# A change to a kernel

A Trainium2 kernel in Tile for eight cores. Each change is traced through the code before it is run; then its result is given, and at the end why.

## The inputs

From the reference program:

~~~python
kernel_name = 'mk_decoder_postln_d1_seqx_r4_b1d858'
~~~

The reference program's inputs, by name, type and shape, before any split over the cores:

~~~text
x: bfloat16 [4, 512, 512]
ctx_1024: bfloat16 [4, 512, 256]
L0_attn_W_in: bfloat16 [512, 2048]
L0_attn_conv_kernel: bfloat16 [1024, 1, 4]
L0_attn_conv_bias: bfloat16 [1024]
L0_attn_W_x: bfloat16 [1024, 160]
L0_attn_W_dt: bfloat16 [128, 1024]
L0_attn_b_dt: bfloat16 [1024]
L0_attn_W_out: bfloat16 [1024, 512]
L0_attn_A_log: bfloat16 [1024, 16]
L0_attn_D: bfloat16 [1024]
L0_xattn_Wq: bfloat16 [128, 256]
L0_xattn_bq: bfloat16 [128]
L0_xattn_Wk: bfloat16 [128, 256]
L0_xattn_bk: bfloat16 [128]
L0_ffn_weight: bfloat16 [512, 512]
L0_ffn_bias: bfloat16 [512]
~~~

## The kernel

This version passes the check below. Lines that stand in the diff are not repeated here, as marked.

~~~python
import numpy as np
from concourse import mybir
import concourse.bass as bass
from concourse.replica_groups import CoreAddress, logical_to_physical_core_id, get_dma_mask_from_physical
A = mybir.AluOpType
F = mybir.ActivationFunctionType
AX = mybir.AxisListType
POOL = mybir.EngineType.Pool
BF = mybir.dt.bfloat16
F32 = mybir.dt.float32
MAGIC = 12582912.0
BIG = 1e30
def input_shard_spec():
    return {
        "x": (("core_a", "core_b"), None, None),
        "ctx_1024": (("core_a", "core_b"), None, None),
        "L0_attn_conv_kernel": ("hbm", None, None),
        "L0_attn_conv_bias": ("hbm",),
        "L0_attn_W_x": ("hbm", None),
        "L0_attn_W_dt": (None, "hbm"),
        "L0_attn_b_dt": ("hbm",),
        "L0_attn_W_out": ("hbm", None),
        "L0_attn_A_log": ("hbm", None),
        "L0_attn_D": ("hbm",),
    }
def route(arm, target_rank):
    base = arm.logical - arm.logical % 8
    me = logical_to_physical_core_id(arm.logical, arm.node_id_4)
    to = logical_to_physical_core_id(base + target_rank, arm.node_id_4)
    peer = CoreAddress.from_physical(to)
    return dict(pid=peer.pnc, routing_id=peer.rid), get_dma_mask_from_physical(me, to)
def low(mask, n):
    out = c = 0
    for b in range(16):
        if mask >> b & 1 and c < n:
            out |= 1 << b
            c += 1
    return out
def kernel(tc, ins, outs):
    nc = tc.nc
# ... lines 41 to 54 stand in the diff
        W = ins["L0_attn_W_in"].rearrange("(k p) (g e) -> p k g e", p=128, g=2)
        S.dma_start(out=x_rows[:, 0:2, :], in_=X[:, 0:2, :])
        pid = SP.partition_id()
        half = pid % 2
        SP.dma_start(out=w_in[:, :, 0, :], in_=W[:, :, 0, bass.ds(half * 512, 512)])
        ck = cp.tile([128, 4, 4], BF, name="ck")
        S.dma_start(out=ck[:], in_=ins["L0_attn_conv_kernel"].rearrange("(p j) o k -> p j (o k)", j=4))
        cb = cp.tile([128, 4], BF, name="cb")
        S.dma_start(out=cb[:], in_=ins["L0_attn_conv_bias"].rearrange("(p j) -> p j", j=4))
        w_x = cp.tile([128, 4, 160], BF, name="w_x")
        S.dma_start(out=w_x[:], in_=ins["L0_attn_W_x"].rearrange("(p j) d -> p j d", j=4))
        SP.dma_start(out=x_rows[:, 2:4, :], in_=X[:, 2:4, :])
        SP.dma_start(out=w_in[:, :, 1, :], in_=W[:, :, 1, bass.ds(half * 512, 512)])
        w_dt = cp.tile([128, 512], BF, name="w_dt")
        SP.dma_start(out=w_dt[:], in_=ins["L0_attn_W_dt"][:, :])
        bdt = cp.tile([1, 512], BF, name="bdt")
        SP.dma_start(out=bdt[:], in_=ins["L0_attn_b_dt"].rearrange("(o e) -> o e", o=1))
        alog = cp.tile([128, 4, 16], BF, name="alog")
# ... lines 73 to 78 stand in the diff
        SP.dma_start(out=c_sb[:], in_=ctx[0].rearrange("(a p) c -> p a c", p=128))
        wq = cp.tile([128, 2, 256], BF, name="wq")
        SP.dma_start(out=wq[:, 0, :], in_=ins["L0_xattn_Wq"][:, :])
        SP.dma_start(out=wq[:, 1, :], in_=ins["L0_xattn_Wk"][:, :])
# ... lines 83 to 105 stand in the diff
        rbc = [cp.tile([32, 256], BF, name=f"rbc{t}") for t in range(2)]
# ... lines 107 to 179 stand in the diff
            u = [cp.tile([128, 4, 2, 128], BF, name=f"u{t}") for t in range(2)]
            uT = [cp.tile([128, 4, 128], BF, name=f"uT{t}") for t in range(2)]
            Be = [cp.tile([128, 16, 128], BF, name=f"Be{t}") for t in range(2)]
            Cb = [cp.tile([128, 2, 16, 128], BF, name=f"Cb{t}") for t in range(2)]
            dB = [cp.tile([128, 16, 128], BF, name=f"dB{t}") for t in range(2)]
# ... lines 185 to 191 stand in the diff
                    SP.dma_start(out=bc_d[th][0], in_=bcs[th][0:16, 0:128])
                    SP.dma_start(out=Be[th][:].rearrange("p n k -> p (n k)"),
# ... lines 194 to 355 stand in the diff
                V.tensor_scalar(xs[:], xm[:], 1.0 / 127.0, 1e-12, A.mult, A.max)
                xi = wp.tile([128, 1], F32, name="xi")
                V.reciprocal(xi[:], xs[:])
                xf = wp.tile([128, 512], F32, name="xf", tag="fB", bufs=1)
                V.tensor_scalar(xf[:], x2[:], xi[:, 0:1], MAGIC, A.mult, A.add)
                xq = wp.tile([128, 512], BF, name="xq", tag="bA", bufs=1)
# ... lines 362 to 456 stand in the diff
~~~

## The check

Each version is built for the chip and then run in the instruction-level simulator with its race detector on. The run must end, and the outputs must be finite and agree with the reference within bounds. A version can fail by a data race, a semaphore race, a deadlock, NaN or inf, wrong values, a read of memory that it has not written, or a refusal by the build. The simulator fills memory that was never written with NaN and refuses most reads of bytes that still belong to an earlier tile. Tile gives a tile its slot at its first write; tiles of one tag take their slots in the order in which the code first writes them, while other ready work may be reordered; a deadlock over slots is found when the kernel is built.

## Change 1, to the kernel above

~~~diff
--- before.py
+++ after.py
@@ -41,14 +41,18 @@
     V, S, G, T, SP = nc.vector, nc.scalar, nc.gpsimd, nc.tensor, nc.sync
     x, ctx = ins["x"], ins["ctx_1024"]
     NJ, NN = 4, 16
-    def pin(i):
-        return tc.keep_in_program_order(i)
+    ET = mybir.EngineType
     with tc.sbuf_pool(name="cst", bufs=1) as cp, tc.sbuf_pool(name="wrk", bufs=2) as wp, \
-            tc.psum_pool(name="ps", bufs=1) as pp, tc.tile_pool(name="dr", bufs=1, space=bass.MemoryType.DRAM) as dp:
-        def ps_d1(dt=F32, n=1024):
-            return pp.tile([128, n], dt, name="d1", tag="d1", bufs=2)
-        def ps1(tag, dt=F32, n=512):
-            return pp.tile([128, n], dt, name=tag, tag=tag)
+            tc.psum_pool(name="ps", bufs=1) as pp, tc.tile_pool(name="dr", bufs=1, space=bass.MemoryType.DRAM) as dp, \
+            tc.manual_schedule(engines={ET.PE, ET.DVE, ET.Activation, ET.Pool}):
+        def ps_d1():
+            return pp.tile([128, 512], F32, name="d1", tag="d1", bufs=3)
+        def ps_gen(dt=F32, n=512):
+            return pp.tile([128, n], dt, name="gen", tag="gen", bufs=2)
+        def ps_yp():
+            return pp.tile([128, 512], F32, name="yp", tag="yp")
+        def ps_op():
+            return pp.tile([128, 2, 512], F32, name="op", tag="op")
         x_rows = cp.tile([128, 4, 512], BF, name="x_rows", tag="sxr")
         w_in = cp.tile([128, 4, 2, 512], BF, name="w_in", tag="swin")
         X = x[0].rearrange("(a p) h -> p a h", p=128)
@@ -73,6 +77,8 @@
         SP.dma_start(out=alog[:], in_=ins["L0_attn_A_log"].rearrange("(p j) n -> p j n", j=4))
         dvec = cp.tile([128, 4], BF, name="dvec")
         SP.dma_start(out=dvec[:], in_=ins["L0_attn_D"].rearrange("(p j) -> p j", j=4))
+        fw = cp.tile([128, 4, 512], BF, name="fw")
+        SP.dma_start(out=fw[:], in_=ins["L0_ffn_weight"].rearrange("(a p) d -> p a d", p=128))
         w_out = cp.tile([128, 4, 512], BF, name="w_out")
         SP.dma_start(out=w_out[:], in_=ins["L0_attn_W_out"].rearrange("(p j) h -> p j h", j=4))
         c_sb = cp.tile([128, 4, 256], BF, name="c_sb")
@@ -83,23 +89,33 @@
         bqk = cp.tile([128, 2], BF, name="bqk")
         SP.dma_start(out=bqk[:, 0:1], in_=ins["L0_xattn_bq"].rearrange("(p o) -> p o", o=1))
         SP.dma_start(out=bqk[:, 1:2], in_=ins["L0_xattn_bk"].rearrange("(p o) -> p o", o=1))
-        fw = cp.tile([128, 4, 512], BF, name="fw")
-        SP.dma_start(out=fw[:], in_=ins["L0_ffn_weight"].rearrange("(a p) d -> p a d", p=128))
         fb = cp.tile([128, 512], BF, name="fb")
-        SP.dma_start(out=fb[:], in_=ins["L0_ffn_bias"][:].partition_broadcast(128))
         x_res = cp.tile([128, 2, 512], BF, name="x_res")
         XR = x[0].rearrange("(f k a) h -> k f a h", f=2, a=2)
-        for th in range(2):
-            SP.dma_start(out=x_res[:, th, :], in_=XR[:, th, bass.ds(half, 1), :].rearrange("k o h -> k (o h)"))
+        def late_loads():
+            SP.dma_start(out=fb[:], in_=ins["L0_ffn_bias"][:].partition_broadcast(128))
+            for th in range(2):
+                SP.dma_start(out=x_res[:, th, :], in_=XR[:, th, bass.ds(half, 1), :].rearrange("k o h -> k (o h)"))
         idn = cp.tile([128, 128], BF, name="idn")
         G.memset(idn[:], 0.0)
         G.affine_select(out=idn[:], in_=idn[:], compare_op=A.not_equal, fill=1.0, base=0,
                         pattern=[[-1, 128]], channel_multiplier=1)
+        onb = cp.tile([128, 128], BF, name="onb")
+        V.memset(onb[:], 1.0)
+        hid_w = cp.tile([128, 512], BF, name="hid_w")
+        V.memset(hid_w[:], 0.0)
         eps = cp.tile([128, 1], F32, name="eps")
         V.memset(eps[:], 1e-5)
         ones = cp.tile([1, 256], BF, name="ones")
         V.memset(ones[:], 1.0)
-        gat = [nc.dram_tensor(f"gat{a}", [128, 8, 512], BF) for a in range(2)]
+        hid = cp.tile([128, 4, 516], BF, name="hid", tag="shid")
+        V.memset(hid[:, :, 0:3], 0.0)
+        mag = cp.tile([128, 1], F32, name="mag")
+        V.memset(mag[:], MAGIC)
+        hV = V.partition_id() % 2
+        S.preload_act_table_set("silu_and_others")
+        hA = S.partition_id() % 2
+        gat = [cp.tile([128, 8, 512], BF, name=f"gat{a}") for a in range(2)]
         pdt = [cp.tile([128, 256], BF, name=f"pdt{t}") for t in range(2)]
         rdt = [cp.tile([128, 256], BF, name=f"rdt{t}") for t in range(2)]
         pbc = [cp.tile([32, 256], BF, name=f"pbc{t}") for t in range(2)]
@@ -107,73 +123,89 @@
         pyo = [cp.tile([128, 512], BF, name=f"pyo{t}") for t in range(2)]
         ryo = [cp.tile([128, 512], BF, name=f"ryo{t}") for t in range(2)]
         rcv = [t[:] for t in rdt + rbc + ryo + gat]
+        def junk(n, cols=128):
+            w = ps_gen()
+            for _ in range(n):
+                T.matmul(w[:, 0:cols], onb[:], hid_w[:, 0:cols], start=True, stop=True)
         with tc.collective(replica_groups=[list(range(8))], shared_outs=rcv, sems=6) as cc:
+            junk(18)
             xT = cp.tile([128, 4, 512], BF, name="xT", tag="sxT")
             def x_transposes(th):
                 for kk in range(2):
-                    pt = ps_d1(BF, 2048)
+                    pt = ps_gen(BF, 1024)
                     ptv = pt[:, 0:512].rearrange("p (k c) -> p k c", k=2)
                     for k in range(2):
                         for a in range(2):
-                            T.transpose(ptv[:, k, a * 128:a * 128 + 128], x_rows[:, th * 2 + a, (kk * 2 + k) * 128:(kk * 2 + k) * 128 + 128], idn[:])
+                            T.transpose(ptv[:, k, a * 128:a * 128 + 128],
+                                        x_rows[:, th * 2 + a, (kk * 2 + k) * 128:(kk * 2 + k) * 128 + 128], idn[:])
                     dst = xT[:, kk * 2:kk * 2 + 2, th * 256:th * 256 + 256]
                     if kk:
                         V.tensor_copy(dst, ptv)
                     else:
-                        pin(S.activation(dst, ptv, F.Copy))
+                        S.activation(dst, ptv, F.Copy)
             x_transposes(0)
+            junk(12)
             diag = cp.tile([128, 4, 5, 128], BF, name="diag")
-            for j in range(NJ):
-                for k in range(4):
-                    G.tensor_scalar(diag[:, j, k, :], idn[:], ck[:, j, k:k + 1], None, A.mult)
             cbf = cp.tile([128, 4], F32, name="cbf")
             V.tensor_copy(cbf[:], cb[:])
+            def diags(j):
+                for k in range(4):
+                    V.tensor_scalar(diag[:, j, k, :], idn[:], ck[:, j, k:k + 1], None, A.mult)
+            diags(0)
+            diags(1)
             hs = cp.tile([128, 4, 2, 2, 128], BF, name="hs")
-            hid = cp.tile([128, 4, 516], BF, name="hid", tag="shid")
-            V.memset(hid[:, :, 0:3], 0.0)
             Wh = w_in[:, :, 0, :].rearrange("p k (e j) -> p k j e", j=4)
             Wg = w_in[:, :, 1, :].rearrange("p k (e j) -> p k j e", j=4)
-            def head(th):
-                dt_ps = ps1("gen")
-                bc_ps = ps1("yp")
+            def head(th, fill=None):
+                xb_ps = ps_yp()
                 t0 = th * 256
-                op = pp.tile([128, 2, 512], F32, name="op", tag="op")
-                for j in range(NJ):
-                    hp = op[:, j % 2, 0:256]
-                    for k in range(4):
-                        T.matmul(hp, Wh[:, k, j, :], xT[:, k, t0:t0 + 256], start=(k == 0), stop=(k == 3))
-                    V.tensor_copy(hid[:, j, 3 + t0:259 + t0], hp)
-                    vp = ps_d1()
-                    for k in range(4):
-                        T.matmul(vp[:, 0:256], diag[:, j, k, :], hid[:, j, t0 + k:t0 + k + 256], start=(k == 0), stop=(k == 3))
-                    pin(S.activation(hs[:, j, th].rearrange("p a k -> p k a"), vp[:, 0:256].rearrange("p (k a) -> p k a", a=2),
-                                     F.Silu, bias=cbf[:, j:j + 1]))
+                op = ps_op()
+                def wx(j):
                     hsj = hs[:, j, th].rearrange("p a k -> p (a k)")
-                    T.matmul(dt_ps[:, 0:256], w_x[:, j, 0:128], hsj, start=(j == 0), stop=(j == NJ - 1))
-                    T.matmul(bc_ps[0:32, 0:256], w_x[:, j, 128:160], hsj, start=(j == 0), stop=(j == NJ - 1))
-                V.tensor_copy(pbc[th][:], bc_ps[0:32, 0:256])
-                V.tensor_copy(pdt[th][:], dt_ps[:, 0:256])
+                    T.matmul(xb_ps[0:32, 256:512], w_x[:, j, 128:160], hsj, start=(j == 0), stop=(j == NJ - 1))
+                    T.matmul(xb_ps[:, 0:256], w_x[:, j, 0:128], hsj, start=(j == 0), stop=(j == NJ - 1))
+                for s in range(NJ + 2):
+                    if s < NJ:
+                        hp = op[:, s % 2, 0:256]
+                        for k in range(4):
+                            T.matmul(hp, Wh[:, k, s, :], xT[:, k, t0:t0 + 256], start=(k == 0), stop=(k == 3))
+                        V.tensor_copy(hid[:, s, 3 + t0:259 + t0], hp)
+                        if th == 0 and s < 2:
+                            diags(s + 2)
+                    if 1 <= s <= NJ:
+                        j = s - 1
+                        vp = ps_d1()
+                        for k in range(4):
+                            T.matmul(vp[:, 0:256], diag[:, j, k, :], hid[:, j, t0 + k:t0 + k + 256], start=(k == 0), stop=(k == 3))
+                        S.activation(hs[:, j, th].rearrange("p a k -> p k a"), vp[:, 0:256].rearrange("p (k a) -> p k a", a=2),
+                                     F.Silu, bias=cbf[:, j:j + 1])
+                    if s >= 2:
+                        wx(s - 2)
+                S.activation(pbc[th][:], xb_ps[0:32, 256:512], F.Copy)
+                V.tensor_copy(pdt[th][:], xb_ps[:, 0:256])
                 for arm in tc.SwitchCoreId([POOL], n=128):
                     kw, m = route(arm, (arm.logical % 8) ^ 1)
                     cc.remote_dma(rbc[th][:], pbc[th][:], remote_sem=cc.sems[th], dma_engine_mask=low(m, 2), **kw)
-                    cc.remote_dma(rdt[th][:], pdt[th][:], remote_sem=cc.sems[th], dma_engine_mask=low(m, 4), **kw)
-                cc.wait_inc(cc.sems[th], 6, acquire=[rdt[th][:], rbc[th][:]])
+                    cc.remote_dma(rdt[th][:], pdt[th][:], remote_sem=cc.sems[th], dma_engine_mask=low(m, 8), **kw)
+                cc.wait_inc(cc.sems[th], 10, acquire=[rdt[th][:], rbc[th][:]])
             head(0)
             x_transposes(1)
+            head(1)
+            late_loads()
+            wmx = cp.tile([128, 4], F32, name="wmx")
+            V.tensor_reduce(wmx[:], fw[:], AX.X, A.max, apply_absolute_value=True)
             Gt = cp.tile([128, 4, 2, 2, 128], BF, name="Gt")
-            head(1)
             for j in range(NJ):
-                gp = ps_d1()
+                gp = ps_gen()
                 for k in range(4):
                     T.matmul(gp[:, 0:512], Wg[:, k, j, :], xT[:, k, :], start=(k == 0), stop=(k == 3))
-                pin(S.activation(Gt[:, j].rearrange("p f a k -> p f k a"),
-                                 gp[:, 0:512].rearrange("p (f k a) -> p f k a", f=2, a=2), F.Silu))
+                S.activation(Gt[:, j].rearrange("p f a k -> p f k a"),
+                             gp[:, 0:512].rearrange("p (f k a) -> p f k a", f=2, a=2), F.Silu)
             for j in range(NJ):
                 G.tensor_scalar(diag[:, j, 4, :], idn[:], dvec[:, j:j + 1], None, A.mult)
-            pin(S.preload_act_table_set("natural_log_exp_and_others"))
+            S.preload_act_table_set("natural_log_exp_and_others")
             aneg = cp.tile([128, 4, 16], F32, name="aneg")
-            pin(S.activation(aneg[:], alog[:], F.Exp))
-            V.tensor_scalar(aneg[:], aneg[:], -1.0, None, A.mult)
+            S.activation(aneg[:], alog[:], F.Exp)
             d20 = cp.tile([128, 4, 16], F32, name="d20")
             a20 = cp.tile([128, 4, 16], F32, name="a20")
             dcat = [cp.tile([128, 4, 3, 128], F32, name=f"dcat{t}") for t in range(2)]
@@ -185,7 +217,9 @@
             wu = [cp.tile([128, 4, 128], BF, name=f"wu{t}") for t in range(2)]
             bcs = [cp.tile([32, 256], BF, name=f"bcs{t}") for t in range(2)]
             bc_d = [dp.tile([3, 16, 128], BF, name=f"bc_d{t}") for t in range(2)]
-            def bc_forms(th):
+            bcT = [cp.tile([128, 64], F32, name=f"bcT{t}") for t in range(2)]
+            gT = [cp.tile([128, 128], BF, name=f"gT{t}") for t in range(2)]
+            def bc_a(th):
                 V.tensor_tensor(bcs[th][:], pbc[th][:], rbc[th][:], A.add)
                 SP.dma_start(out=bc_d[th][1:3].rearrange("a n k -> n a k"), in_=bcs[th][16:32, :].rearrange("q (a k) -> q a k", a=2))
                 if th:
@@ -194,162 +228,266 @@
                                  in_=bc_d[th][0].rearrange("n k -> (n k)").partition_broadcast(128))
                 SP.dma_start(out=Cb[th][:].rearrange("p a n k -> p (a n k)"),
                              in_=bc_d[th][1:3].rearrange("a n k -> (a n k)").partition_broadcast(128))
-                if not th:
-                    for c in range(2):
-                        bp = ps_d1()
-                        for n in range(8):
-                            T.matmul(bp[:, n * 128:n * 128 + 128], idn[0:32, c * 8 + n:c * 8 + n + 1].to_broadcast([32, 128]),
-                                     bcs[th][:, 0:128], start=True, stop=True)
-                        dst = Be[th][:, c * 8:c * 8 + 8, :].rearrange("p n k -> p (n k)")
-                        if c:
-                            S.activation(dst, bp[:], F.Copy)
-                        else:
-                            V.tensor_copy(dst, bp[:])
-                tp = ps1("yp", BF, 1024)
+            def bc_t(th):
+                tp = ps_gen(BF, 1024)
                 for a in range(2):
                     T.transpose(tp[:, a * 32:a * 32 + 32], bcs[th][:, a * 128:a * 128 + 128], idn[0:32, 0:32])
-                bcT = cp.tile([128, 64], BF, name=f"bcT{th}")
-                V.tensor_copy(bcT[:], tp[:, 0:64])
-                eng = G if th else V
-                eng.tensor_tensor(dB[th][:], idn[:].unsqueeze(1).to_broadcast([128, 16, 128]),
-                                  bcT[:, 32:48].unsqueeze(2).to_broadcast([128, 16, 128]), A.mult)
+                V.tensor_copy(bcT[th][:], tp[:, 0:64])
+            def dB_make(th, eng, n0, n1):
+                eng.tensor_tensor(dB[th][:, n0:n1, :], idn[:].unsqueeze(1).to_broadcast([128, n1 - n0, 128]),
+                                  bcT[th][:, 32 + n0:32 + n1].unsqueeze(2).to_broadcast([128, n1 - n0, 128]), A.mult)
+            def g_make(th):
                 pr = cp.tile([128, 16], F32, name=f"pr{th}")
-                V.tensor_tensor(pr[:], bcT[:, 0:16], bcT[:, 16:32], A.mult)
+                V.tensor_tensor(pr[:], bcT[th][:, 0:16], bcT[th][:, 16:32], A.mult)
                 gs = cp.tile([128, 1], F32, name=f"gs{th}")
                 V.tensor_reduce(gs[:], pr[:], AX.X, A.add)
-                gT = cp.tile([128, 128], BF, name=f"gT{th}")
-                V.tensor_scalar(gT[:], idn[:], gs[:, 0:1], None, A.mult)
-                return gT
-            onb = cp.tile([128, 128], BF, name="onb")
-            V.memset(onb[:], 1.0)
-            def softplus(th, j0, j1):
-                n = (j1 - j0) * 256
-                js = slice(j0, j1)
-                dps = ps_d1()
-                for jj in range(j0, j1):
+                V.tensor_scalar(gT[th][:], idn[:], gs[:, 0:1], None, A.mult)
+            def sp_mm(th, j0, n):
+                dps = ps_d1() if not th else ps_gen()
+                for jj in range(j0, j0 + n):
                     o = dps[:, (jj - j0) * 256:(jj - j0) * 256 + 256]
                     wj = w_dt[:].rearrange("p (e j) -> p j e", j=4)[:, jj, :]
                     T.matmul(o, bdt[:].rearrange("o (e j) -> o j e", j=4)[:, jj, :], ones[:], start=True, stop=False)
                     T.matmul(o, wj, pdt[th][:], start=False, stop=False)
                     T.matmul(o, wj, rdt[th][:], start=False, stop=True)
-                mt = wp.tile([128, 1024], F32, name="mt", bufs=1)
-                V.tensor_scalar(mt[:, 0:n], dps[:, 0:n], 40.0, None, A.min)
-                pin(S.activation(mt[:, 0:n], mt[:, 0:n], F.Exp))
-                pin(S.activation(mt[:, 0:n], mt[:, 0:n], F.Ln, bias=1.0))
+                return dps
+            def sp_exp(dps, n):
+                mt = wp.tile([128, 512], F32, name="mt", bufs=2)
+                V.tensor_scalar(mt[:, 0:n * 256], dps[:, 0:n * 256], 40.0, None, A.min)
+                S.activation(mt[:, 0:n * 256], mt[:, 0:n * 256], F.Exp)
+                S.activation(mt[:, 0:n * 256], mt[:, 0:n * 256], F.Ln, bias=1.0)
+                return mt
+            def sp_fin(th, j0, n, dps, mt):
+                js = slice(j0, j0 + n)
                 dc = dcat[th]
-                V.tensor_tensor(dc[:, js, 0:2, :].rearrange("p j a k -> p j (a k)"), dps[:, 0:n].rearrange("p (j c) -> p j c", c=256),
-                                mt[:, 0:n].rearrange("p (j c) -> p j c", c=256), A.max)
+                dr = dps[:, 0:n * 256].rearrange("p (j c) -> p j c", c=256)
+                V.tensor_tensor(dc[:, js, 0:2, :].rearrange("p j a k -> p j (a k)"), dr,
+                                mt[:, 0:n * 256].rearrange("p (j c) -> p j c", c=256), A.max)
                 V.tensor_tensor(dc[:, js, 2, :], dc[:, js, 0, :], dc[:, js, 1, :], A.add)
+                if th:
+                    V.tensor_tensor(d20[:, js, :], aneg[:, js, :], dc[:, js, 2, 0:1].to_broadcast([128, n, 16]), A.mult)
+                V.memset(dc[:, js, 2, 0:1], BIG)
                 V.tensor_tensor(u[th][:, js].rearrange("p j a k -> p j (a k)"), dc[:, js, 0:2, :].rearrange("p j a k -> p j (a k)"),
                                 hs[:, js, th].rearrange("p j a k -> p j (a k)"), A.mult)
-                if th:
-                    V.tensor_tensor(d20[:, js, :], aneg[:, js, :], dc[:, js, 2, 0:1].to_broadcast([128, j1 - j0, 16]), A.mult)
-                V.memset(dc[:, js, 2, 0:1], BIG)
-                if th:
-                    S.activation(a20[:, js, :], d20[:, js, :], F.Exp)
-                tp = ps1("gen", BF, 1024)
-                for jj in range(j0, j1):
+            def ut_make(th, j0, n):
+                tp = ps_gen(BF, 1024)
+                for jj in range(j0, j0 + n):
                     T.transpose(tp[:, jj * 128:jj * 128 + 128], u[th][:, jj, 1, :], idn[:])
-                V.tensor_copy(uT[th][:, js, :], tp[:, j0 * 128:j1 * 128].rearrange("p (j e) -> p j e", e=128))
-            def wu_make(th, gT):
-                g_ps = ps1("gen")
-                T.matmul(g_ps[:, 0:128], onb[:], gT[:], start=True, stop=True)
+                V.tensor_copy(uT[th][:, j0:j0 + n, :], tp[:, j0 * 128:(j0 + n) * 128].rearrange("p (j e) -> p j e", e=128))
+            def wu_mm(th):
+                g_ps = ps_gen()
+                T.matmul(g_ps[:, 0:128], onb[:], gT[th][:], start=True, stop=True)
+                return g_ps
+            def wu_fin(th, g_ps):
                 gb = cp.tile([128, 128], BF, name=f"gb{th}")
                 V.tensor_copy(gb[:], g_ps[:, 0:128])
                 V.tensor_tensor(wu[th][:], u[th][:, :, 0, :], gb[:].unsqueeze(1).to_broadcast([128, 4, 128]), A.mult)
-            softplus(0, 0, 1)
-            g0 = bc_forms(0)
-            softplus(0, 1, 4)
-            wu_make(0, g0)
+            carry = [cp.tile([128, 16], BF, name=f"carry{j}") for j in range(NJ)]
+            tmp0 = [cp.tile([128, 16], BF, name=f"tmp{j}") for j in range(NJ)]
+            Eu, bu, su, qu, yu, zu, opu = {}, {}, {}, {}, {}, {}, {}
+            def thj(g):
+                return g // 8, g // 2 % 4, g % 2
+            def exps(g, part):
+                th, j, h = thj(g)
+                if part == 0:
+                    Eu[g] = wp.tile([128, 3, 8, 128], BF, name="E", bufs=4)
+                for n in range(part * 4, part * 4 + 4):
+                    S.activation(Eu[g][:, :, n, :], dcat[th][:, j], F.Exp, scale=aneg[:, j, h * 8 + n:h * 8 + n + 1])
+            def bmul(g, eng):
+                th, j, h = thj(g)
+                bu[g] = wp.tile([128, 8, 128], BF, name="b", bufs=3)
+                eng.tensor_tensor(bu[g][:], Be[th][:, h * 8:h * 8 + 8], u[th][:, j, 0, :].unsqueeze(1).to_broadcast([128, 8, 128]), A.mult)
+            def t1d1(g):
+                th, j, h = thj(g)
+                t1 = wp.tile([128, 8, 128], BF, name="t1", bufs=2)
+                if th and h == 0:
+                    V.tensor_tensor(tmp0[j][:], a20[:, j, :], carry[j][:], A.mult)
+                V.tensor_tensor(t1[:], Eu[g][:, 1], bu[g][:], A.mult)
+                ds = []
+                for q in range(2):
+                    cs = slice(h * 8 + q * 4, h * 8 + q * 4 + 4)
+                    d1 = ps_d1()
+                    T.matmul(d1[:], uT[th][:, j, :], dB[th][:, cs], start=True, stop=False)
+                    if th:
+                        T.matmul(d1[:].rearrange("p (n k) -> p n k", k=128)[:, :, 0], idn[:], tmp0[j][:, cs], start=False, stop=False)
+                    T.matmul(d1[:], idn[:], t1[:, q * 4:q * 4 + 4], start=False, stop=True)
+                    ds.append(d1)
+                su[g] = (wp.tile([128, 8, 128], BF, name="so", bufs=3), ds)
+            def scan(g):
+                so, ds = su[g]
+                for q in range(2):
+                    V.tensor_tensor_scan(so[:, q * 4:q * 4 + 4].rearrange("p n k -> p (n k)"),
+                                         Eu[g][:, 2, q * 4:q * 4 + 4].rearrange("p n k -> p (n k)"), ds[q][:], 0.0, A.mult, A.add)
+            def qodd(g, eng):
+                th, j, h = thj(g)
+                qu[g] = wp.tile([128, 8, 2, 128], BF, name="q_", bufs=2)
+                eng.tensor_tensor(qu[g][:, :, 1, :], su[g][0][:], Cb[th][:, 1, h * 8:h * 8 + 8], A.mult)
+            def pqe(g):
+                th, j, h = thj(g)
+                so, E, q_ = su[g][0], Eu[g], qu[g]
+                p_ = wp.tile([128, 8, 128], BF, name="p_", bufs=2)
+                hs_ = slice(h * 8, h * 8 + 8)
+                if th:
+                    V.tensor_tensor(p_[:, :, 0], E[:, 0, :, 0], carry[j][:, hs_], A.mult)
+                else:
+                    V.memset(p_[:, :, 0], 0.0)
+                V.tensor_tensor(p_[:, :, 1:128], E[:, 0, :, 1:128], so[:, :, 0:127], A.mult)
+                if not th:
+                    V.tensor_copy(carry[j][:, hs_], so[:, :, 127])
+                    if h:
+                        pass
+                V.tensor_tensor(q_[:, :, 0, :], p_[:], Cb[th][:, 0, hs_], A.mult)
+            def ymm(g):
+                th, j, h = thj(g)
+                if h == 0:
+                    yu[g // 2] = ps_yp()
+                    y = yu[g // 2]
+                    T.matmul(y[:, 0:256], diag[:, j, 4, :], hs[:, j, th].rearrange("p a k -> p (a k)"), start=True, stop=False)
+                    T.matmul(y[:, 0:128], idn[:], wu[th][:, j, :], start=False, stop=False)
+                y = yu[g // 2]
+                for n in range(8):
+                    T.matmul(y[:, 0:256], idn[:], qu[g][:, n].rearrange("p a k -> p (a k)"), start=False, stop=(h == 1 and n == 7))
+            def yz_make(i):
+                th, j = i // 4, i % 4
+                zu[i] = wp.tile([128, 256], BF, name="yz", bufs=2)
+                V.tensor_tensor(zu[i][:], yu[i][:, 0:256], Gt[:, j, th].rearrange("p a k -> p (a k)"), A.mult)
+            def outproj(i):
+                th, j = i // 4, i % 4
+                if j == 0:
+                    opu[th] = ps_op()
+                for a in range(2):
+                    T.matmul(opu[th][:, a, :], zu[i][:, a * 128:a * 128 + 128], w_out[:, j, :], start=(j == 0), stop=(j == NJ - 1))
             wT = cp.tile([128, 4, 512], BF, name="wT", tag="sxr")
             atT = cp.tile([128, 4, 512], BF, name="atT", tag="sxT")
-            def ffn_prep():
-                wmx = cp.tile([128, 4], F32, name="wmx")
-                V.tensor_reduce(wmx[:], fw[:], AX.X, A.max, apply_absolute_value=True)
+            wqz = cp.tile([128, 4, 512], BF, name="wqz", tag="swin")
+            def ffn_chain():
                 wsc = cp.tile([128, 4], F32, name="wsc")
                 winv = cp.tile([128, 4], F32, name="winv")
                 V.tensor_scalar(wsc[:], wmx[:], 1e-8, 1.0 / 127.0, A.max, A.mult)
                 V.reciprocal(winv[:], wsc[:])
-                wqz = cp.tile([128, 4, 512], BF, name="wqz", tag="swin")
-                mag = cp.tile([128, 1], F32, name="mag")
-                V.memset(mag[:], MAGIC)
+                yield
                 for a in range(4):
                     wf = wp.tile([128, 512], F32, name="wf", tag="fC", bufs=1)
                     G.tensor_scalar(wf[:], fw[:, a, :], winv[:, a:a + 1], mag[:, 0:1], A.mult, A.add)
                     G.tensor_scalar(wqz[:, a, :], wf[:], -MAGIC, wsc[:, a:a + 1], A.add, A.mult)
-                    tp = ps1("gen", BF, 1024)
+                    yield
+                    yield
+                    tp = ps_gen(BF, 1024)
                     for kd in range(4):
                         T.transpose(tp[:, kd * 128:kd * 128 + 128], wqz[:, a, kd * 128:kd * 128 + 128], idn[:])
                     S.activation(wT[:, :, a * 128:a * 128 + 128], tp[:, 0:512].rearrange("p (k o) -> p k o", k=4), F.Copy)
             ctxT = cp.tile([128, 2, 512], BF, name="ctxT")
             wqT = cp.tile([128, 2, 2, 128], BF, name="wqT")
             qk = cp.tile([128, 2, 512], F32, name="qk", tag="shid")
-            def attn_prep_a():
+            def attn_chain():
                 bqf = cp.tile([128, 2], F32, name="bqf")
                 V.tensor_copy(bqf[:], bqk[:])
                 for c in range(2):
-                    tp = ps1("gen", BF, 1024)
+                    tp = ps_gen(BF, 1024)
                     for a in range(4):
                         T.transpose(tp[:, a * 128:a * 128 + 128], c_sb[:, a, c * 128:c * 128 + 128], idn[:])
                     for w in range(2):
                         T.transpose(tp[:, 512 + w * 128:640 + w * 128], wq[:, w, c * 128:c * 128 + 128], idn[:])
                     S.activation(ctxT[:, c, :], tp[:, 0:512], F.Copy)
                     V.tensor_copy(wqT[:, c, :, :], tp[:, 512:768].rearrange("p (w d) -> p w d", w=2))
+                    yield
                 for w in range(2):
-                    qp = ps1("gen")
+                    qp = ps_gen()
                     for c in range(2):
                         T.matmul(qp[:], wqT[:, c, w, :], ctxT[:, c, :], start=(c == 0), stop=(c == 1))
                     S.activation(qk[:, w, :], qp[:], F.Identity, bias=bqf[:, w:w + 1])
-            def attn_prep_b(m):
-                ep = ps1("gen")
-                T.matmul(ep[:], qk[:, 0, m * 128:m * 128 + 128], qk[:, 1, :], start=True, stop=True)
-                nm = wp.tile([128, 1], F32, name="nm")
-                V.tensor_reduce(nm[:], ep[:], AX.X, A.max, negate=True)
-                pe = wp.tile([128, 512], BF, name="pe")
-                sm = wp.tile([128, 1], F32, name="sm")
-                S.activation(pe[:], ep[:], F.Exp, bias=nm[:, 0:1], accum_out=sm[:, 0:1])
-                rs = wp.tile([128, 1], F32, name="rs")
-                V.reciprocal(rs[:], sm[:])
-                pn = wp.tile([128, 512], BF, name="pn")
-                V.tensor_scalar(pn[:], pe[:], rs[:, 0:1], None, A.mult)
-                tp = ps1("gen", BF, 1024)
-                for a in range(4):
-                    T.transpose(tp[:, a * 128:a * 128 + 128], pn[:, a * 128:a * 128 + 128], idn[:])
-                S.activation(atT[:, :, m * 128:m * 128 + 128], tp[:, 0:512].rearrange("p (a m) -> p a m", a=4), F.Copy)
-            def layernorm(dst, src, nm):
+                    yield
+                for m in range(4):
+                    ep = ps_gen()
+                    T.matmul(ep[:], qk[:, 0, m * 128:m * 128 + 128], qk[:, 1, :], start=True, stop=True)
+                    yield
+                    nm = wp.tile([128, 1], F32, name="nm")
+                    V.tensor_reduce(nm[:], ep[:], AX.X, A.max, negate=True)
+                    yield
+                    pe = wp.tile([128, 512], BF, name="pe", bufs=1)
+                    sm = wp.tile([128, 1], F32, name="sm")
+                    S.activation(pe[:], ep[:], F.Exp, bias=nm[:, 0:1], accum_out=sm[:, 0:1])
+                    yield
+                    rs = wp.tile([128, 1], F32, name="rs")
+                    V.reciprocal(rs[:], sm[:])
+                    pn = wp.tile([128, 512], BF, name="pn", bufs=1)
+                    V.tensor_scalar(pn[:], pe[:], rs[:, 0:1], None, A.mult)
+                    yield
+                    tp = ps_gen(BF, 1024)
+                    for a in range(4):
+                        T.transpose(tp[:, a * 128:a * 128 + 128], pn[:, a * 128:a * 128 + 128], idn[:])
+                    S.activation(atT[:, :, m * 128:m * 128 + 128], tp[:, 0:512].rearrange("p (a m) -> p a m", a=4), F.Copy)
+            def prep1_chain():
+                bc_a(1)
+                yield
+                bc_t(1)
+                dps = sp_mm(1, 0, 2)
+                yield
+                dB_make(1, V, 0, 8)
+                mt = sp_exp(dps, 2)
+                yield
+                sp_fin(1, 0, 2, dps, mt)
+                dB_make(1, V, 8, 16)
+                yield
+                ut_make(1, 0, 2)
+                dps = sp_mm(1, 2, 2)
+                g_make(1)
+                yield
+                mt = sp_exp(dps, 2)
+                g_ps = wu_mm(1)
+                yield
+                sp_fin(1, 2, 2, dps, mt)
+                S.activation(a20[:], d20[:], F.Exp)
+                yield
+                ut_make(1, 2, 2)
+                wu_fin(1, g_ps)
+            def ln_stats(src, nm):
                 st = wp.tile([128, 6], F32, name=nm + "st")
                 V.bn_stats(st[:], src)
                 mv = wp.tile([128, 2], F32, name=nm + "mv")
                 V.bn_aggr(mv[:], st[:])
+                return mv
+            def ln_rstd(mv, nm):
                 rstd = wp.tile([128, 1], F32, name=nm + "rs")
                 S.activation(rstd[:], mv[:, 1:2], F.Ln, bias=eps[:, 0:1])
                 S.activation(rstd[:], rstd[:], F.Exp, scale=-0.5)
+                return rstd
+            def ln_apply(dst, src, mv, rstd):
                 V.tensor_scalar(dst, src, mv[:, 0:1], rstd[:, 0:1], A.subtract, A.mult)
-            hA = S.partition_id() % 2
-            hV = V.partition_id() % 2
-            def tail(th, op):
+            def tail_chain(th):
+                op = opu[th]
                 S.activation(pyo[th][:], op[:, bass.ds(1 - hA, 1), :].rearrange("p o h -> p (o h)"), F.Copy)
                 for arm in tc.SwitchCoreId([POOL], n=128):
                     kw, m = route(arm, (arm.logical % 8) ^ 1)
-                    cc.remote_dma(ryo[th][:], pyo[th][:], remote_sem=cc.sems[2 + th], dma_engine_mask=low(m, 4), **kw)
-                cc.wait_inc(cc.sems[2 + th], 4, acquire=[ryo[th][:]])
+                    cc.remote_dma(ryo[th][:], pyo[th][:], remote_sem=cc.sems[2 + th], dma_engine_mask=low(m, 8), **kw)
+                cc.wait_inc(cc.sems[2 + th], 8, acquire=[ryo[th][:]])
                 z = wp.tile([128, 512], F32, name="z", tag="fA", bufs=1)
                 V.tensor_tensor(z[:], op[:, bass.ds(hV, 1), :].rearrange("p o h -> p (o h)"), x_res[:, th, :], A.add)
+                yield
                 z2 = wp.tile([128, 512], F32, name="z2", tag="fB", bufs=1)
                 V.tensor_tensor(z2[:], z[:], ryo[th][:], A.add)
+                mv = ln_stats(z2[:], "l1")
+                yield
+                rstd = ln_rstd(mv, "l1")
                 x1 = wp.tile([128, 512], BF, name="x1", tag="bA", bufs=1)
-                layernorm(x1[:], z2[:], "l1")
-                tp = ps1("gen", BF, 1024)
+                ln_apply(x1[:], z2[:], mv, rstd)
+                yield
+                tp = ps_gen(BF, 1024)
                 for k in range(4):
                     T.transpose(tp[:, k * 128:k * 128 + 128], x1[:, k * 128:k * 128 + 128], idn[:])
                 x1T = wp.tile([128, 512], BF, name="x1T", tag="bB", bufs=1)
                 S.activation(x1T[:], tp[:, 0:512], F.Copy)
-                r2 = ps1("gen")
+                yield
+                r2 = ps_gen()
                 T.matmul(r2[:], idn[:], x1[:], start=True, stop=False)
                 for k in range(4):
                     T.matmul(r2[:], x1T[:, k * 128:k * 128 + 128], atT[:, k, :], start=False, stop=(k == 3))
+                yield
+                mv = ln_stats(r2[:], "l2")
+                yield
+                rstd = ln_rstd(mv, "l2")
                 x2 = wp.tile([128, 512], F32, name="x2", tag="fA", bufs=1)
-                layernorm(x2[:], r2[:], "l2")
+                ln_apply(x2[:], r2[:], mv, rstd)
                 xm = wp.tile([128, 1], F32, name="xm")
                 V.tensor_reduce(xm[:], x2[:], AX.X, A.max, apply_absolute_value=True)
                 xs = wp.tile([128, 1], F32, name="xs")
@@ -362,95 +500,113 @@
                 V.tensor_scalar(xq[:], xf[:], MAGIC, None, A.subtract)
                 xb = wp.tile([128, 512], F32, name="xb", tag="fC", bufs=1)
                 G.tensor_tensor(xb[:], x2[:], fb[:], A.add)
-                tp = ps1("gen", BF, 1024)
+                yield
+                tp = ps_gen(BF, 1024)
                 for k in range(4):
                     T.transpose(tp[:, k * 128:k * 128 + 128], xq[:, k * 128:k * 128 + 128], idn[:])
                 xqT = wp.tile([128, 512], BF, name="xqT", tag="bB", bufs=1)
                 S.activation(xqT[:], tp[:, 0:512], F.Copy)
-                y3 = ps1("gen")
+                yield
+                y3 = ps_gen()
                 for k in range(4):
                     T.matmul(y3[:], xqT[:, k * 128:k * 128 + 128], wT[:, k, :], start=(k == 0), stop=(k == 3))
+                yield
                 r3 = wp.tile([128, 512], F32, name="r3", tag="fA", bufs=1)
                 V.scalar_tensor_tensor(r3[:], y3[:], xs[:, 0:1], xb[:], A.mult, A.add)
-                o3 = wp.tile([128, 512], BF, name="o3", tag="bC", bufs=1)
-                layernorm(o3[:], r3[:], "l3")
+                mv = ln_stats(r3[:], "l3")
+                yield
+                rstd = ln_rstd(mv, "l3")
+                o3 = wp.tile([128, 512], BF, name="o3", tag="bC", bufs=2)
+                ln_apply(o3[:], r3[:], mv, rstd)
+                yield
                 ov = outs[0].rearrange("b (f k a) h -> f k b a h", f=2, a=2)
                 for arm in tc.SwitchCoreId([POOL, mybir.EngineType.SP], n=128):
                     r = arm.logical % 8
                     kw, m = route(arm, 0)
                     if r:
-                        cc.remote_dma(gat[th][:, r, :], o3[:], remote_sem=cc.sems[4 + th], dma_engine_mask=low(m, 4), **kw)
+                        cc.remote_dma(gat[th][:, r, :], o3[:], remote_sem=cc.sems[4 + th], dma_engine_mask=low(m, 8), **kw)
                     else:
-                        cc.wait_inc(cc.sems[4 + th], 28, acquire=[gat[th][:]])
+                        cc.wait_inc(cc.sems[4 + th], 56, acquire=[gat[th][:]])
                         SP.dma_start(out=ov[th, :, 0, 0, :], in_=o3[:])
                         SP.dma_start(out=ov[th, :, 0, 1, :], in_=gat[th][:, 1, :])
                         SP.dma_start(out=ov[th, :, 1:4, :, :].rearrange("k b a h -> k b (a h)"),
                                      in_=gat[th][:, 2:8, :].rearrange("k (b a) h -> k b (a h)", a=2))
-            carry = [cp.tile([128, 16], BF, name=f"carry{j}") for j in range(NJ)]
-            for it in range(8):
-                th, j = it // 4, it % 4
-                if j == 0:
-                    op = pp.tile([128, 2, 512], F32, name="op", tag="op")
-                if it == 1:
-                    g1 = bc_forms(1)
-                    softplus(1, 0, 4)
-                    wu_make(1, g1)
-                E = wp.tile([128, 3, 16, 128], BF, name="E")
-                b = wp.tile([128, 16, 128], BF, name="b")
-                ue = u[th][:, j, 0, :].unsqueeze(1).to_broadcast([128, 16, 128])
-                if it == 0:
-                    V.tensor_tensor(b[:], Be[th][:], ue, A.mult)
+            bc_a(0)
+            d0 = sp_mm(0, 0, 1)
+            V.tensor_scalar(aneg[:], aneg[:], -1.0, None, A.mult)
+            m0 = sp_exp(d0, 1)
+            bc_t(0)
+            opb = ps_op()
+            for c in range(4):
+                o = opb[:, c % 2, :] if c < 2 else ps_gen()[:]
+                for n in range(4):
+                    T.matmul(o[:, n * 128:n * 128 + 128], idn[0:32, c * 4 + n:c * 4 + n + 1].to_broadcast([32, 128]),
+                             bcs[0][:, 0:128], start=True, stop=True)
+                if c < 2:
+                    V.tensor_copy(Be[0][:, c * 4:c * 4 + 4, :].rearrange("p n k -> p (n k)"), o)
                 else:
-                    G.tensor_tensor(b[:], Be[th][:], ue, A.mult)
-                t1 = wp.tile([128, 16, 128], BF, name="t1")
-                so = wp.tile([128, 16, 128], BF, name="so")
-                if th:
-                    tmp0 = wp.tile([128, 16], BF, name="tmp0")
-                    V.tensor_tensor(tmp0[:], a20[:, j, :], carry[j][:], A.mult)
-                for h in range(2):
-                    ns = slice(h * 8, h * 8 + 8)
-                    for n in range(h * 8, h * 8 + 8):
-                        S.activation(E[:, :, n, :], dcat[th][:, j], F.Exp, scale=aneg[:, j, n:n + 1])
-                    V.tensor_tensor(t1[:, ns], E[:, 1, ns], b[:, ns], A.mult)
-                    d1 = ps_d1()
-                    d1v = d1[:].rearrange("p (n k) -> p n k", k=128)
-                    for q in range(2):
-                        cs = slice(h * 8 + q * 4, h * 8 + q * 4 + 4)
-                        o = d1[:, q * 512:q * 512 + 512]
-                        T.matmul(o, uT[th][:, j, :], dB[th][:, cs], start=True, stop=False)
-                        if th:
-                            T.matmul(d1v[:, q * 4:q * 4 + 4, 0], idn[:], tmp0[:, cs], start=False, stop=False)
-                        T.matmul(o, idn[:], t1[:, cs], start=False, stop=True)
-                    V.tensor_tensor_scan(so[:, ns].rearrange("p n k -> p (n k)"), E[:, 2, ns].rearrange("p n k -> p (n k)"),
-                                         d1[:], 0.0, A.mult, A.add)
-                q_ = wp.tile([128, 16, 2, 128], BF, name="q_")
-                p_ = wp.tile([128, 16, 128], BF, name="p_", bufs=1)
-                G.tensor_tensor(q_[:, :, 1, :], so[:], Cb[th][:, 1], A.mult)
-                V.tensor_tensor(p_[:, :, 1:128], E[:, 0, :, 1:128], so[:, :, 0:127], A.mult)
-                if th:
-                    V.tensor_tensor(p_[:, :, 0], E[:, 0, :, 0], carry[j][:], A.mult)
-                else:
-                    V.memset(p_[:, :, 0], 0.0)
-                    V.tensor_copy(carry[j][:], so[:, :, 127])
-                V.tensor_tensor(q_[:, :, 0, :], p_[:], Cb[th][:, 0], A.mult)
-                y_ps = ps1("yp")
-                hsj = hs[:, j, th].rearrange("p a k -> p (a k)")
-                T.matmul(y_ps[:, 0:256], diag[:, j, 4, :], hsj, start=True, stop=False)
-                T.matmul(y_ps[:, 0:128], idn[:], wu[th][:, j, :], start=False, stop=False)
-                for n in range(NN):
-                    T.matmul(y_ps[:, 0:256], idn[:], q_[:, n].rearrange("p a k -> p (a k)"), start=False, stop=(n == NN - 1))
-                yz = wp.tile([128, 256], BF, name="yz")
-                V.tensor_tensor(yz[:], y_ps[:, 0:256], Gt[:, j, th].rearrange("p a k -> p (a k)"), A.mult)
-                for a in range(2):
-                    T.matmul(op[:, a, :], yz[:, a * 128:a * 128 + 128], w_out[:, j, :], start=(j == 0), stop=(j == NJ - 1))
-                if it == 1:
-                    attn_prep_a()
-                    attn_prep_b(0)
-                if it == 2:
-                    attn_prep_b(1)
-                    attn_prep_b(2)
-                    ffn_prep()
-                if it == 3:
-                    attn_prep_b(3)
-                if j == 3:
-                    tail(th, op)
+                    S.activation(Be[0][:, c * 4:c * 4 + 4, :].rearrange("p n k -> p (n k)"), o, F.Copy)
+            sp_fin(0, 0, 1, d0, m0)
+            exps(0, 0)
+            exps(0, 1)
+            bmul(0, V)
+            ut_make(0, 0, 1)
+            dB_make(0, V, 0, 8)
+            bmul(1, G)
+            d1_ = sp_mm(0, 1, 2)
+            m1_ = sp_exp(d1_, 2)
+            d2_ = sp_mm(0, 3, 1)
+            m2_ = sp_exp(d2_, 1)
+            exps(1, 0)
+            exps(1, 1)
+            dB_make(0, V, 8, 16)
+            t1d1(0)
+            sp_fin(0, 1, 2, d1_, m1_)
+            ut_make(0, 1, 2)
+            scan(0)
+            sp_fin(0, 3, 1, d2_, m2_)
+            ut_make(0, 3, 1)
+            g_make(0)
+            gp0 = wu_mm(0)
+            wu_fin(0, gp0)
+            c_prep, c_ffn, c_attn, c_tail = prep1_chain(), ffn_chain(), attn_chain(), None
+            done = set()
+            def side(*order):
+                for c in order:
+                    if c is None or id(c) in done:
+                        continue
+                    try:
+                        next(c)
+                        return True
+                    except StopIteration:
+                        done.add(id(c))
+                return False
+            for g in range(1, 17):
+                if g < 16:
+                    t1d1(g)
+                if g >= 3 and g % 2 == 1:
+                    yz_make((g - 3) // 2)
+                    outproj((g - 3) // 2)
+                    if g == 9:
+                        c_tail = tail_chain(0)
+                qodd(g - 1, G)
+                if g + 1 < 16:
+                    exps(g + 1, 0)
+                side(c_prep, c_tail)
+                pqe(g - 1)
+                side(c_attn, c_tail)
+                if g + 1 < 16:
+                    bmul(g + 1, G)
+                    exps(g + 1, 1)
+                side(c_ffn, c_attn, c_tail)
+                if g < 16:
+                    scan(g)
+                ymm(g - 1)
+                side(c_attn, c_tail)
+            while side(c_attn, c_ffn, c_tail):
+                pass
+            yz_make(7)
+            outproj(7)
+            c_tail = tail_chain(1)
+            while side(c_tail):
+                pass
~~~

### Trace

1. The diff in order.
- Scheduling and PSUM helpers: `pin` goes and `tc.manual_schedule(engines={ET.PE, ET.DVE, ET.Activation, ET.Pool})` comes in. PSUM tags become `d1` (bufs 3), `gen` (bufs 2), `yp` and `op`.
- Loads: `fw` is loaded earlier; `fb` and `x_res` move into `late_loads()`.
- Constants: `onb`, `hid_w`, `hid`, `mag`, `hV`, `hA` move up. `gat` becomes SBUF tiles. `junk` matmuls are added.
- Head: `diag` is built on VectorE. dt and bc partial sums share one `yp` bank. `wx` is skewed by two steps. Masks widen to 8, waits to 10.
- Per-half preparation is split into `bc_a`, `bc_t`, `dB_make`, `g_make`, `sp_mm`, `sp_exp`, `sp_fin`, `ut_make`, `wu_mm`, `wu_fin`.
- The scan loop becomes 16 half units, with generators `prep1_chain`, `ffn_chain`, `attn_chain`, `tail_chain` advanced by `side`.
- Tail: semaphore waits are 8 and 56.

2. PSUM size. `d1` 3 × 2 KiB, `gen` 2 × 2 KiB (512 fp32 or 1024 bf16), `yp` 2 KiB, `op` 4 KiB: 3 + 2 + 1 + 2 = 8 banks. This fits exactly.

3. SBUF growth. `gat` adds 2 × 8 KiB and `hid_w` 1 KiB per partition. `E` is 4 × 6 KiB = 24 KiB, as 2 × 12 was. `b` goes 8 to 6, `q_` 16 to 8, `so` 8 to 6, `t1` 8 to 4 KiB. The reductions absorb most of the growth.

4. Does the shared `yp` bank in `head` break accumulation? At j=0 the bc matmul starts on columns 256:512 of quadrant 0, then the dt matmul with `start=(j == 0)` clears the bits of the whole bank in all four quadrants. The Trainium skill's PSUM page says a second `first_mm` makes the other group's next matmul overwrite instead of add. At j=1 the bc matmul (start False) would then overwrite its j=0 sum, if `start` lowers to `first_mm` as written. The quoted lines are `T.matmul(xb_ps[0:32, 256:512], ..., start=(j == 0)` followed by `T.matmul(xb_ps[:, 0:256], ..., start=(j == 0)`. At j=1 bc is issued first, with its bits clear: it overwrites and sets them; j=2 and j=3 add. The sum of bc thus loses its j=0 term on this reading. That is a wrong-value fault on the chip.

5. Are semaphore counts consistent? `low(m, 2)` plus `low(m, 8)` gives 10, matching `wait_inc(cc.sems[th], 10`. The gather has 7 senders × 8 = 56, matching. `cc.sems` has 6 entries, indices 0 to 5. These counts close.

6. Does `d1` with three slots block before the loop? `d0` is released by `sp_fin(0, 0, 1...)`. `d1_` and `d2_` are live when `t1d1(0)` takes two tiles; the second waits for `d1_`. VectorE's next work is `sp_fin(0, 1, 2, d1_, m1_)`, whose `m1_` came from earlier ScalarE work, so the slot is freed. `scan(0)` comes later. This closes.

7. `gen` with two slots inside the loop needs the chains numbered. Each trip calls `side` four times: prep, attn, ffn, attn, while those are unfinished.
- Prep: P0 `bc_a`; P1 `bc_t` and `sp_mm(1, 0, 2)`; P2 `sp_exp`; P3 `sp_fin`; P4 `ut_make`, `sp_mm(1, 2, 2)`; P5 `sp_exp`, `wu_mm(1)`; P6 `sp_fin`; P7 `ut_make`, `wu_fin`. Trip g runs P(g-1).
- Ffn: F0 scale; F1 a=0 quantize; F2 empty (second `yield`); F3 transposes a=0 and quantizes a=1; F4 empty; F5 transposes a=1. Trip g runs F(g-1).
- Attn: two segments a trip; g=3 runs A4 (ep) and A5; g=4 A6, A7; g=5 A8 (tp, next ep) and A9; g=6 A10, A11.

8. First trips. g=2: P1 leaves one `gen` tile live, and the A2 and A3 tiles are read at once. g=3: that tile and `ep`, two live. g=4: P3 frees the first, A6 frees `ep`, F3 takes one and reads it at once. No trip exceeds two in a blocking way.

9. g=5: P4 ends with `dps` (call it B) live, from `dps = ps_d1() if not th else ps_gen()` with th=1. A8 uses a short `tp`, then `ep`: two live.

10. g=6: P5 runs `g_ps = wu_mm(1)`, another `gen` tile (C). B and `ep` hold both slots. Can C get one? ScalarE reaches `S.activation(pe[:], ep[:], F.Exp, ...)` in A10 behind `exps(7, 0)` and the softplus exponentials; none of these needs C or later TensorE work. `ep` is freed and C is written, so this closes.

11. Still g=6, third `side`: F5 runs `tp = ps_gen(BF, 1024)` and its transposes. B's last read is `V.tensor_tensor(dc..., dr, mt..., A.max)` in P6; C's is `V.tensor_copy(gb[:], g_ps[:, 0:128])` in P7. Both slots are occupied, so TensorE stops at the a=1 transposes until P6 runs on VectorE.

12. Can VectorE reach P6? Its order from there: `scan(6)` (its d1 matmuls precede F5 on TensorE), A11 `pn`, then at g=7 `t1d1(7)`, whose `exps(7, 1)` precedes F5 on ScalarE; then, because 7 is odd, `yz_make((7 - 3) // 2)` = `yz_make(2)`; only afterwards `side(c_prep, c_tail)` with P6. `yz_make(2)` reads `yu[2]`, completed by `ymm(4)` at g=5 and `ymm(5)` at g=6. `ymm(g - 1)` at g=6 stands after `side(c_ffn, ...)`, so `ymm(5)` is queued on TensorE behind the F5 transposes.

13. The cycle: F5 transposes wait for B's slot; B waits for P6 on VectorE; P6 stands behind `yz_make(2)`; that waits for `ymm(5)`; that stands behind F5 on TensorE. Could reordering break it? PE and DVE are both named in `tc.manual_schedule`, which fixes the written order on them, and `gen` tiles are first written in code order. C is freed only later, at P7. No slot opens otherwise.

14. Weighing. The slot cycle at g=6 is independent of timing and is found while the kernel is built, before the bank-clearing suspicion of step 4 could show. The forecast is a deadlock over the two `gen` slots. The remaining doubt is how strictly the manual schedule holds VectorE's order.

Verdict before the run: it deadlocks (chance of passing: 8 in 100).

### Result

The version deadlocked.

~~~text
concourse.bass_interp.DeadlockException: Deadlock detected!
Tile gen_1434 (needed by I-1435, InstMatmult from kernel.py::377) is waiting for a slot of tag 'gen' (without tag= or offset=, a tile's tag is its name) of pool 'ps' (bufs=2); all of that tag's slots are held by gen_1352, gen_1418.
If the tiles on a line above must be live at the same time, raise bufs= for their tag or give some of them another tag.
Core 0, ins I-1436, InstMatmult from kernel.py::377 deadlocked waiting for instruction I-1435, InstMatmult from kernel.py::377 to start in instruction I-1436
Core 0, ins I-1437, InstMatmult from kernel.py::377 deadlocked waiting for instruction I-1436, InstMatmult from kernel.py::377 to start in instruction I-1437
Core 0, ins I-1439, InstActivation from kernel.py::378 deadlocked waiting for instruction I-1435, InstMatmult from kernel.py::377 to complete in instruction I-1439
Core 0, ins I-1439, InstActivation from kernel.py::378 deadlocked waiting for instruction I-1437, InstMatmult from kernel.py::377 to complete in instruction I-1439
Core 0, ins I-1439, InstActivation from kernel.py::378 deadlocked waiting for instruction I-1438, InstMatmult 
~~~

## Trying a fix

Step 13 found it: `gen_1434` is the a=1 tile of `ffn_chain`, its holders `gen_1352` (B, `sp_mm(1, 2, 2)`) and `gen_1418` (C, `wu_mm(1)`); the cut message omits VectorE's side. Moving `wu_mm(1)` to P7 frees a slot. Step 4's lost bc term is mended by a separate bank.

~~~diff
--- before.py
+++ after.py
@@ -159,9 +159,10 @@
             def head(th, fill=None):
                 xb_ps = ps_yp()
+                bc_ps = ps_gen()
                 t0 = th * 256
                 op = ps_op()
                 def wx(j):
                     hsj = hs[:, j, th].rearrange("p a k -> p (a k)")
-                    T.matmul(xb_ps[0:32, 256:512], w_x[:, j, 128:160], hsj, start=(j == 0), stop=(j == NJ - 1))
+                    T.matmul(bc_ps[0:32, 0:256], w_x[:, j, 128:160], hsj, start=(j == 0), stop=(j == NJ - 1))
                     T.matmul(xb_ps[:, 0:256], w_x[:, j, 0:128], hsj, start=(j == 0), stop=(j == NJ - 1))
                 for s in range(NJ + 2):
@@ -182,5 +183,5 @@
                     if s >= 2:
                         wx(s - 2)
-                S.activation(pbc[th][:], xb_ps[0:32, 256:512], F.Copy)
+                S.activation(pbc[th][:], bc_ps[0:32, 0:256], F.Copy)
                 V.tensor_copy(pdt[th][:], xb_ps[:, 0:256])
                 for arm in tc.SwitchCoreId([POOL], n=128):
@@ -435,5 +436,4 @@
                 yield
                 mt = sp_exp(dps, 2)
-                g_ps = wu_mm(1)
                 yield
                 sp_fin(1, 2, 2, dps, mt)
@@ -441,5 +441,5 @@
                 yield
                 ut_make(1, 2, 2)
-                wu_fin(1, g_ps)
+                wu_fin(1, wu_mm(1))
             def ln_stats(src, nm):
                 st = wp.tile([128, 6], F32, name=nm + "st")
~~~

At g=6 only B outlasts its segment, and `ep` is freed by A10 before F5 needs a slot. At g=8 P7 takes a short transpose tile and then `g_ps`, while `ep` holds the other slot. In `head` no other `gen` tile is live, so `bc_ps` adds no bank. The doubt left is a fault hidden behind the build: the count given by `low(m, 8)`, or the SBUF tiles of `gat`. Chance of passing: 74 in 100.

The patched version passed the check.

The pass confirms that the build closes and the values agree, though the patched version was not run on a chip. It also clears the forecast's doubts about `low(m, 8)` and `gat`. Moving `wu_mm(1)` cures the slot cycle for the check. It gives up the gap between that matmul and its copy. The `bc_ps` hunk gives up the shared bank; no run tested it alone, so step 4's fault is not proven.

## Why change 1 failed

The rule that decides the case is in the message: a tile of a tag whose slots are all held waits for a release. The written order, fixed on TensorE and VectorE by `tc.manual_schedule`, closes the circle. Before the change those two engines were not under it, and `wu_make` copied `g_ps` right after its matmul while `softplus` took its `dps` from tag `d1`.

On a chip. The build stops while the instructions are being ordered, so no program exists and nothing reaches a chip.

The trace in hindsight. The forecast was right, by the true cause: steps 11 to 13 decided it, and the tile ids agree with its order. Three summary phrases of step 1 are false. "Masks widen to 8" overlooks that the `rbc` send keeps `low(m, 2)`; step 5 uses the right 2 + 8 = 10. "`diag` is built on VectorE" holds for taps 0 to 3 only; `diag[:, j, 4, :]` stays on `G`. Among the constants said to "move up", `hid_w` is new: the diff adds it and removes no earlier one. Step 14's doubt about VectorE's order is settled by the deadlock itself: had VectorE run the `sp_fin(1, 2, 2, dps, mt)` of P6 ahead of `yz_make(2)`, the slot of `dps` would have come free. The second fault that step 4 suspects, the dt matmul's `start` clearing the bank under bc, was never run without the first; the patched version cannot have it, since `bc_ps = ps_gen()` has its own bank.

To carry over. When interleaved chains share a tag under a manual schedule, list the live tiles at each new first write; if they hold all the slots, check that the last read of at least one of them is not queued behind work that needs the blocked engine.
